# A change to a kernel

A Trainium2 kernel in Tile. Each change is traced through the code before it is run; then its result is given, and at the end why.

## The kernel

This version passes the check below. Parts that the changes do not touch are left out, as marked.

~~~python
from contextlib import ExitStack
import concourse.bass as bass
import concourse.tile as tile
from concourse import mybir
from concourse._compat import with_exitstack
F32 = mybir.dt.float32
BF = mybir.dt.bfloat16
I32 = mybir.dt.int32
AF = mybir.ActivationFunctionType
ALU = mybir.AluOpType
AX = mybir.AxisListType
PSUM = bass.MemoryType.PSUM
DRAM = bass.MemoryType.DRAM
HEADS = 8
DIM = 16
SCALE = 0.25
EPS = 1e-5
SLOPE = 0.1
FAR = 1e30
@with_exitstack
def general_path(ctx: ExitStack, tc: tile.TileContext, x, src, dst, edge_attr,
                              edge_weight, Wq, bq, Wk, bk, Wv, bv, Wo, bo, lam, out):
    nc = tc.nc
    N, F = x.shape
    E = src.shape[0]
    P = 128
    NH = -(-N // P)
    NREST = N - (NH - 1) * P
    NPART, NFIN = 14, 7
    assert F == P and NH % NPART == 0 and NH % NFIN == 0
    J = E // P
    EREST = E - J * P
    B = 4
    assert J % B == 0 and 0 < EREST < P
    C = 16
# ... lines 36 to 38 left out
    R = 32
    LOG, ATT, DST = 24, 24, 25
    consts = ctx.enter_context(tc.tile_pool(name="consts", bufs=1))
    dram = ctx.enter_context(tc.tile_pool(name="dram", bufs=1, space=DRAM))
# ... lines 43 to 45 left out
    jp = consts.tile([P, P], I32, name="jp")
    nc.gpsimd.iota(jp, pattern=[[1, P]], base=0, channel_multiplier=-1)
    ident = consts.tile([P, P], F32, name="ident")
    nc.vector.tensor_scalar(ident, jp, 0.0, None, op0=ALU.is_equal)
# ... lines 50 to 52 left out
    nc.vector.tensor_scalar(ident_hi, ident, float(P), None, op0=ALU.mult)
    earlier = consts.tile([P, P], F32, name="earlier")
    nc.vector.tensor_scalar(earlier, jp, 0.0, None, op0=ALU.is_lt)
    later = consts.tile([P, P], F32, name="later")
    nc.vector.tensor_scalar(later, jp, 0.0, None, op0=ALU.is_gt)
    slots = consts.tile([P, P], BF, name="slots")
    nc.gpsimd.iota(slots, pattern=[[1, P]], base=0, channel_multiplier=0,
                   allow_small_or_imprecise_dtypes=True)
# ... lines 61 to 72 left out
    for lo in range(0, NH, NPART):
# ... lines 74 to 87 left out
    with tc.tile_pool(name="wload", bufs=2) as wload, \
            tc.tile_pool(name="wps", bufs=2, space=PSUM) as wps:
        for w, to in ((Wq, wqv[:, 0, :]), (Wv, wqv[:, 1, :]), (Wk, wk), (Wo, wo)):
# ... lines 91 to 95 left out
    edges = tc.alloc_tile_pool(name="edges", bufs=1)
# ... lines 97 to 101 left out
    att = edges.tile([P, J + 1], F32, name="att")
# ... lines 103 to 105 left out
    with tc.tile_pool(name="prep", bufs=1) as prep:
        nc.vector.memset(dst_i[:, J:], 0)
        per_edge(dst, dst_i)
        part = prep.tile([P, J + 1], I32, name="part")
# ... lines 110 to 112 left out
        part = prep.tile([P, J + 1], I32, name="part2")
        nc.vector.tensor_single_scalar(part, dst_i, 7, op=ALU.logical_shift_right)
        nc.vector.tensor_copy(hi_b, part)
        per_edge(src, src_i)
        weight = prep.tile([P, J + 1], F32, name="weight")
# ... lines 118 to 122 left out
        blank = prep.tile([P, C * R], F32, name="blank")
# ... lines 124 to 135 left out
    with tc.tile_pool(name="node", bufs=2) as node, \
            tc.tile_pool(name="node_ps", bufs=2, space=PSUM) as node_ps, \
            tc.tile_pool(name="hist", bufs=4) as hist, \
            tc.tile_pool(name="hist_ps", bufs=1, space=PSUM) as hist_ps:
        for lo in range(0, NH, NPART):
# ... lines 141 to 172 left out
        upto = hist.tile([P, NH], F32, name="upto", bufs=1)
        nc.vector.tensor_tensor_scan(upto, degree, zeros, 0.0, op0=ALU.add, op1=ALU.add)
        before_ps = hist_ps.tile([P, 1], F32, name="before_ps")
        nc.tensor.matmul(before_ps, later, upto[:, NH - 1:NH], start=True, stop=True)
        before = hist.tile([P, 1], F32, name="before", bufs=1)
        nc.vector.tensor_copy(before, before_ps)
        nc.vector.tensor_scalar(end, upto, before, None, op0=ALU.add)
        nc.vector.tensor_sub(start, end, degree)
    def to_rows(pool, at, shape, name):
# ... lines 182 to 192 left out
    with tc.tile_pool(name="work", bufs=3) as work, \
            tc.tile_pool(name="tables", bufs=3) as tables, \
            tc.tile_pool(name="edge_ps", bufs=1, space=PSUM) as edge_ps:
        whole = edge_attr[:J * P, :].rearrange("(p j) f -> p j f", p=P)
        table = start
        for j, nb, p in groups:
# ... lines 199 to 225 left out
            at = work.tile([P, 2, B], F32, name="at")
# ... lines 227 to 230 left out
                same = work.tile([P, P], F32, name="same", bufs=2)
# ... lines 232 to 256 left out
            line = work.tile([P, B, R], F32, name="line")
# ... lines 258 to 270 left out
    W = 512
    NB = W // P
    lists = ordered.rearrange("(g s e c) r -> s e g (c r)", g=4, s=NS, e=P)
    kept = states.rearrange("(g s e c) r -> s e g c r", g=4, s=NS, e=P)
    with tc.tile_pool(name="scan", bufs=2) as scan, \
            tc.tile_pool(name="scan_ps", bufs=2, space=PSUM) as scan_ps, \
            tc.tile_pool(name="back_ps", bufs=2, space=PSUM) as back_ps:
        last_d, last_m, last_den, last_num = None, None, None, None
        for s in range(NS):
            ls = scan.tile([P, 4, C, R], F32, name="ls", bufs=3)
            nc.sync.dma_start(ls.rearrange("p g c r -> p g (c r)"), lists[s])
            for c0 in range(0, C, NB):
                logit = scan.tile([P, NB, 4 * R], F32, name="logit")
                weight = scan.tile([P, NB, 4 * R], F32, name="weight")
# ... lines 285 to 289 left out
                l_ps = scan_ps.tile([P, W], F32, name="l_ps")
# ... lines 291 to 308 left out
                far = scan.tile([P, W], F32, name="far")
# ... lines 310 to 314 left out
                keep = scan.tile([P, W], F32, name="keep")
# ... lines 316 to 319 left out
                ew = scan.tile([P, W], F32, name="ew")
                nc.vector.tensor_mul(ew, e, a_ps)
                den = scan.tile([P, W], F32, name="den")
                num = scan.tile([P, W], F32, name="num")
# ... lines 324 to 338 left out
    with tc.tile_pool(name="ends", bufs=1) as ends, \
            tc.tile_pool(name="fin", bufs=2) as fin, \
            tc.tile_pool(name="fin_ps", bufs=2, space=PSUM) as fin_ps:
# ... lines 342 to 344 left out
        some = ends.tile([P, NH], F32, name="some")
        nc.vector.tensor_scalar(some, degree, 0.0, None, op0=ALU.is_gt)
# ... lines 347 to 355 left out
        rows = to_rows(ends, spot, [P, 4, NH], "rows")
        for lo in range(0, NH, NFIN):
            st = fin.tile([P, NFIN, 4, 3 * R], F32, name="st", bufs=3)
# ... lines 359 to 363 left out
            part = slice(lo, lo + NFIN)
# ... lines 365 to 373 left out
            sums = fin.tile([P, 2, NFIN, LOG], F32, name="sums")
# ... lines 375 to 394 left out
            nc.vector.tensor_mul(h.rearrange("p n (h d) -> p (n h) d", d=DIM),
                                 v_sb[:, part, :].rearrange("p n (h d) -> p (n h) d", d=DIM),
                                 score.rearrange("p n h -> p (n h)")[:, :, None]
                                 .to_broadcast([P, NFIN * HEADS, DIM]))
            y = fin.tile([P, NFIN, F], F32, name="y")
            for i in range(0, NFIN, B):
                nb = min(B, NFIN - i)
                h_ps = fin_ps.tile([P, B, P], F32, name="h_ps")
                for b in range(nb):
                    nc.tensor.transpose(h_ps[:, b, :], h[:, i + b, :], ident)
                hT = fin.tile([P, B, P], F32, name="hT")
                nc.scalar.copy(hT[:, :nb], h_ps[:, :nb])
# ... lines 407 to 410 left out
                o = fin.tile([P, B, F], F32, name="o")
                nc.scalar.copy(o[:, :nb], o_ps[:, :nb])
                nc.vector.scalar_tensor_tensor(o[:, :nb], o[:, :nb], SLOPE, o[:, :nb], op0=ALU.mult,
# ... lines 414 to 420 left out
def ordered_path(ctx: ExitStack, tc: tile.TileContext, flag, x, src, dst, edge_attr, edge_weight,
                 Wq, bq, Wk, bk, Wv, bv, Wo, bo, lam, out):
    nc = tc.nc
    N, F = x.shape
    E = src.shape[0]
    P = 128
    NI = -(-N // P)
    NP = P * NI
    BE, JN = 512, 4
    NB = -(-E // BE)
    S = 5
    T = (NB + S - 1) // S
    G = T - 1
    RB = 4
    RW = NB // RB
    RC = RB * BE
    EL = E - (NB - 1) * BE
    assert S * G + 1 == NB and NB % RB == 0 and EL % JN == 0
    W = 42
# ... lines 440 to 445 stand in the diff
    LAST = N // 2 - (NU - 1) * P
    assert NI % 2 == 0 and NU % CU == 0 and N % 2 == 0 and 96 <= LAST < P
# ... lines 448 to 455 stand in the diff
        return t + 2 if len(of) == 1 and t < T else None
    dram = ctx.enter_context(tc.tile_pool(name="dram", bufs=1, space=DRAM))
# ... lines 458 to 466 stand in the diff
    ident = consts.tile([P, P], F32, name="ident")
    nc.vector.tensor_scalar(ident, jp, 0.0, None, op0=ALU.is_equal)
    third = consts.tile([P, 1], F32, name="third")
    threes = consts.tile([P, W], F32, name="threes")
    nc.gpsimd.iota(threes, pattern=[[3, W]], base=0, channel_multiplier=-1,
                   allow_small_or_imprecise_dtypes=True)
    nc.vector.tensor_scalar(threes, threes, 0.0, None, op0=ALU.is_le)
    nc.vector.tensor_reduce(third, threes, AX.X, ALU.add)
    before = consts.tile([P, 1], F32, name="before")
# ... lines 476 to 490 stand in the diff
    b3 = consts.tile([3, 3, F], BF, name="b3")
    bv3, bk3, bo3 = [b3[:, i, None, :].to_broadcast([3, JN, F]) for i in range(3)]
# ... lines 493 to 501 stand in the diff
    for to in ends_t:
# ... lines 503 to 508 stand in the diff
    load = edges.enter_context(tc.tile_pool(name="load", bufs=2))
    pinned = {}
    def pin(inst):
        engine = str(inst.ins.engine)
        if engine in pinned:
            tc.add_manual_dep(inst.ins, pinned[engine], mybir.DependencyInfo(
                mybir.DependencyClass.NoSync, mybir.DependencyReason.DATA), reason="in order")
        pinned[engine] = inst.ins.name
        return inst
    def rows_in(to, t, q):
        top, cut = (RW - 1) * RC, 96
        pin(q.dma_start(to[0:cut, :], t[:cut * RC].rearrange("(r c) -> r c", c=RC)))
        pin(q.dma_start(to[cut:RW - 1, :], t[cut * RC:top].rearrange("(r c) -> r c", c=RC)))
        pin(q.dma_start(to[RW - 1:RW, :E - top], t[None, top:E]))
    qqs, st, eas, behind, base_v = {}, {}, {}, {}, {}
    def block_rows(t):
        lo = t if t < G else t - 1
        return lo, slice(0, S * G) if t < G else slice(1, S * G + 1)
    def fetch(t):
        if t >= T:
            return
        at, part = block_rows(t)
# ... lines 531 to 543 stand in the diff
        win = st[t]["win"] = load.tile([K3, S, F], BF, name="win")
        for s in range(S):
            pin(nc.sync.dma_start(win[:, s, :], q3_table[bass.ds(base_v[t][s] * 3, K3), :]))
    def fetch_edges(g):
        if g < S * T:
            ea = load.tile([P, JN * F], F32, name="ea", bufs=EA)
            b0 = (g % S * G + g // S) * BE
            n = min(BE, E - b0)
            if n < BE:
# ... lines 553 to 556 left out
    def gather(g):
        if g < S * T:
            qq = gath.tile([P, JN, 2, F], F32, name="qq")
            for j in range(JN):
                rows = pin(nc.gpsimd.indirect_dma_start(
                    out=qq[:, j, 0, :], out_offset=None, in_=q_table,
                    in_offset=bass.IndirectOffsetOnAxis(
                        ap=src_i[:, g % S * G + g // S, j:j + 1], axis=0)))
                if (g - LOOK, j) in behind:
                    tc.add_manual_dep(rows.ins, behind[g - LOOK, j], mybir.DependencyInfo(
# ... lines 567 to 569 left out
    def units(t, lo, n, c):
        return t[lo * 2 * P:(lo + n) * 2 * P, :].rearrange("(u p k) c -> p u (k c)", p=P, k=2)
    def nodes_in(to, lo, n, q):
        to = to.rearrange("p (u k) f -> p u (k f)", k=2)
# ... lines 574 to 578 left out
        pin(q.dma_start(to[:, :full, :], units(x, lo, full, F)))
    with tc.tile_pool(name="prep", bufs=1) as prep, \
            tc.tile_pool(name="node", bufs=2) as node, \
            tc.tile_pool(name="prep_ps", bufs=2, space=PSUM) as prep_ps, \
            tc.tile_pool(name="node_ps", bufs=3, space=PSUM) as node_ps:
        lam_sb = prep.tile([RW, 1], F32, name="lam_sb")
        pin(nc.sync.dma_start(lam_sb, lam[None, :].to_broadcast([RW, 1])))
        w_in = prep.tile([P, 4, F], F32, name="w_in")
        pin(nc.sync.dma_start(w_in[:, 0, :], Wq))
        src_r = prep.tile([RW, RC], I32, name="src_r", tag="step")
        nc.gpsimd.memset(src_r[96:, :], 0)
        weight = prep.tile([RW, RC], F32, name="weight")
        nc.gpsimd.memset(weight[96:, :], 1.0)
        dst_r = prep.tile([RW, RC + 2], I32, name="dst_r")
        nc.gpsimd.memset(dst_r[96:, :], N)
        nc.gpsimd.memset(dst_r[:, 0:1], -1)
        xq = prep.tile([P, NI, F], F32, name="xq")
        LOADS = [0, 2, 4] + list(range(CU, NU + 1, CU))
        for lo, hi in zip(LOADS, LOADS[1:]):
            nodes_in(xq[:, 2 * lo:2 * hi, :], lo, hi - lo, nc.sync)
            if lo == 0:
                pin(nc.sync.dma_start(bq_all, bq[None, :].to_broadcast([P, F])))
        rows_in(src_r, src, nc.sync)
        rows_in(weight, edge_weight.rearrange("e o -> (e o)"), nc.sync)
        rows_in(dst_r[:, 1:RC + 1], dst, nc.sync)
        pin(nc.gpsimd.dma_start(dst_r[1:, 0:1], dst[RC - 1:(RW - 1) * RC:RC, None]))
        pin(nc.gpsimd.dma_start(dst_r[:RW - 1, RC + 1:], dst[RC:(RW - 1) * RC + 1:RC, None]))
        b_row = prep.tile([1, 3, F], F32, name="b_row")
        for i, b in enumerate((bv, bk, bo)):
            pin(nc.sync.dma_start(b_row[:, i, :], b[None, :]))
        due = prep.tile([1, T, S], F32, name="due")
        nc.gpsimd.iota(due, pattern=[[RATE, T], [START, S]], base=0, channel_multiplier=0,
# ... lines 611 to 619 stand in the diff
        pin(nc.sync.dma_start(tops[:, T - 1:, S - 1:S], dst[None, E - 1:E, None]))
        for i, w in enumerate((Wv, Wk, Wo)):
            pin(nc.gpsimd.dma_start(w_in[:, i + 1, :], w))
        lam_v = nc.values_load(lam_sb[0:1, 0:1].bitcast(I32))
        with tc.If(lam_v != 0x3F800000):
            nc.gpsimd.tensor_tensor(weight, weight, lam_sb.to_broadcast([RW, RC]), op=ALU.pow)
        def show():
            of = prep.tile([K4, JN, S, W], F32, name="of_f", tag="of", bufs=2)
            nc.gpsimd.iota(of, pattern=[[1, JN], [JN, S], [0, W]], base=1, channel_multiplier=-1,
                           allow_small_or_imprecise_dtypes=True)
            nc.vector.tensor_scalar(shows, of, 0.0, -1.0, op0=ALU.is_equal, op1=ALU.mult)
            nc.gpsimd.iota(of[0:1], pattern=[[0, JN], [0, S], [1, W]], base=1, channel_multiplier=0,
                           allow_small_or_imprecise_dtypes=True)
            nc.vector.tensor_copy(shows[0:1], of[0:1])
        show()
        def turn_edges(of, to, which=range(RB)):
            cols = of.rearrange("r (a p j) -> r a j p", a=RB, j=JN)
            for a in which:
                t_ps = prep_ps.tile([P, JN, RW], F32, name="t_ps")
                for j in range(JN):
                    pin(nc.tensor.transpose(t_ps[:, j, :], cols[:, a, j, :], ident[:RW, :RW]))
                pin(nc.vector.tensor_copy(to[:, a:NB:RB, :], t_ps.rearrange("p j r -> p r j")))
        dst_f = dst_r.bitcast(F32)
# ... lines 643 to 670 stand in the diff
            base_c = prep.tile([RW, RB], F32, name="base_c")
            pin(nc.vector.tensor_copy(base_c, dst_f[:, 1:RC + 1:BE]))
            for a in range(RB):
                part = rel[:, a * BE:(a + 1) * BE]
                pin(nc.vector.tensor_scalar(part, part, base_c[:, a:a + 1], 1.0, op0=ALU.subtract,
                                            op1=ALU.add))
            rel_b = got["rel_b"] = of_tile().rearrange("r (a e) -> r a e", a=RB)
# ... lines 678 to 699 stand in the diff
            pin(nc.scalar.copy(to, w_ps))
        def turn_ws():
            for i, to in ((1, wv), (2, wk), (3, wo)):
                turn_w(i, to)
        def biases():
            terms = prep.tile([1, 3, 3, F], BF, name="terms", tag="terms")
            rest = prep.tile([1, 3, F], F32, name="rest")
            pin(nc.vector.tensor_copy(terms[:, 0], b_row))
            pin(nc.vector.tensor_sub(rest, b_row, terms[:, 0]))
            pin(nc.vector.tensor_copy(terms[:, 1], rest))
            pin(nc.vector.tensor_sub(terms[:, 2], rest, terms[:, 1]))
            for i in range(3):
                pin(nc.sync.dma_start(b3[i:i + 1], terms[:, i]))
        def statistics(lo, hi):
# ... lines 714 to 722 left out
            pin(nc.vector.scalar_tensor_tensor(apart, apart, F / 4.0, apart, op0=ALU.mult,
                                               op1=ALU.mult))
            pin(nc.vector.tensor_add(sq, sq, apart))
            return lo, hi, total, sq
        def scale(lo, hi, total, sq):
            of = inv[:, lo:hi]
            pin(nc.scalar.activation(of, sq, AF.Sqrt, bias=eps, scale=1.0 / F))
            pin(nc.vector.reciprocal(of, of))
            pin(nc.vector.scalar_tensor_tensor(shift[:, lo:hi], total, -0.5, of, op0=ALU.mult,
                                               op1=ALU.mult))
        GN = -(-NI // JN)
# ... lines 734 to 736 left out
        def rectify(g):
            for i in tiles_of(g):
                pin(nc.scalar.activation(xq[:, i, :], xq[:, i, :], AF.Relu, bias=shift[:, i:i + 1],
                                         scale=inv[:, i:i + 1]))
# ... lines 741 to 759 left out
        def terms_q(g):
            if g < GN:
# ... lines 762 to 765 left out
                pin(nc.scalar.copy(q3[:, :, 0, :], q))
                pin(nc.vector.tensor_sub(q, q, q3[:, :, 0, :]))
            if g > 0:
# ... lines 769 to 771 left out
                pin(nc.scalar.copy(q3[:, :, 1, :], q))
# ... lines 773 to 781 left out
        def measure(upto):
            while parts and parts[0][0] < (upto + 1) * JN:
                measured.append(statistics(*parts.pop(0)))
        def ready(upto):
            while measured and measured[0][0] < (upto + 1) * JN:
                scale(*measured.pop(0))
        measure(1)
        ready(1)
        for g in range(-2, GN):
            if g + 2 < GN:
                rectify(g + 2)
            if 0 <= g + 1 < GN:
# ... lines 794 to 799 left out
                side[g]()
            if 9 <= g < 9 + AHEAD:
                fetch_edges(g - 9)
        for g in range(LOOK):
            gather(g)
        edges_4()
        for g in range(GN + 1):
# ... lines 807 to 816 stand in the diff
        nc.vector.tensor_scalar(found[:, 0:1], found[:, 0:1], 0.0, None, op0=ALU.is_lt)
        base_f = prep.tile([1, T, S], F32, name="base_f", tag="terms")
# ... lines 819 to 824 stand in the diff
        halo = prep.tile([1, 8], F32, name="halo")
        nc.vector.tensor_tensor(halo[:, 1:S], base_f[:, 0, 1:S], base_f[:, 1, 1:S], op=ALU.is_equal)
        nc.vector.tensor_reduce(found[:, 2:3], halo[:, 1:S], AX.X, ALU.max)
        nc.vector.tensor_sub(halo[:, 0:S - 2], base_f[:, 1, 2:S], base_f[:, 0, 1:S - 1])
        nc.vector.tensor_scalar(halo[:, 0:S - 2], halo[:, 0:S - 2], float(W) - 0.5, None, op0=ALU.is_lt)
        nc.vector.tensor_reduce(found[:, 3:4], halo[:, 0:S - 2], AX.X, ALU.max)
        far = top_f
        nc.vector.tensor_sub(far, base_f, due)
        nc.vector.tensor_reduce(found[:, 4:5], far, AX.XY, ALU.min)
# ... lines 834 to 842 stand in the diff
        if u < NU - 1:
            pin(nc.sync.dma_start(to, units(x, u, 1, F)[:, 0, :]))
        else:
            pin(nc.gpsimd.memset(to[96:, :], 0.0))
            pin(nc.sync.dma_start(to[:LAST, :],
                                  x[u * UN:, :].rearrange("(p k) f -> p (k f)", k=2)))
    class Nodes:
        def __init__(self, of):
            self.of = of
            self.n = 2 * len(of)
            self.h = self.hT = None
        def load_x(self, to=None):
            self.x = fin.tile([P, JN, F], F32, name="x_in", bufs=5) if to is None else to
# ... lines 856 to 872 stand in the diff
            for b in range(lo, min(hi, self.n)):
                n = 2 * self.of[b // 2] + b % 2
                pin(nc.scalar.activation(self.h[:, b, :], self.x[:, b, :], AF.Relu,
                                         bias=shift[:, n:n + 1], scale=inv[:, n:n + 1]))
        def add_sums(self):
            for ab, more in self.more:
# ... lines 879 to 885 stand in the diff
            score = self.score = fin.tile([P, JN, HEADS], F32, name="score")
            pin(nc.vector.tensor_add(score[:, :n], num[:, :, 0:HEADS], num[:, :, HEADS:2 * HEADS]))
            pin(nc.vector.tensor_add(score[:, :n], score[:, :n], num[:, :, 2 * HEADS:]))
        def turn(self, to):
            for b in range(self.n):
                pin(nc.tensor.transpose(to[:, b, :], self.h[:, b, :], ident))
            if self.hT is None:
                self.hT = fin.tile([P, JN, P], F32, name="hT")
            pin(nc.scalar.copy(self.hT[:, :self.n], to[:, :self.n]))
# ... lines 895 to 902 left out
        def weigh(self, to):
            pin(nc.vector.tensor_mul(
# ... lines 905 to 907 left out
                .to_broadcast([P, self.n * HEADS, DIM])))
        def project_o(self, to):
# ... lines 910 to 913 left out
            pin(nc.scalar.activation(o, to[:, :n], AF.Copy, scale=SLOPE))
# ... lines 915 to 919 left out
        def store(self):
            for i, u in enumerate(self.of):
                y = self.x[:, 2 * i:2 * i + 2, :].rearrange("p k f -> p (k f)")
                if u < NU - 1:
                    pin(nc.sync.dma_start(units(out, u, 1, F)[:, 0, :], y))
                else:
                    pin(nc.sync.dma_start(out[u * UN:, :].rearrange("(p k) f -> p (k f)", k=2),
                                          y[:LAST, :]))
    pairs, todo = {}, sorted((stored_at(u), u) for u in range(NU) if stored_at(u) is not None)
    for t in range(0, T - 1, 2):
        if len(todo) > 1 and todo[1][0] <= t:
            pairs[t] = Nodes([todo.pop(0)[1], todo.pop(0)[1]])
    rest = [u for _, u in todo] + [u for u in range(NU) if stored_at(u) is None]
    rest = [Nodes(rest[i:i + 2]) for i in range(0, len(rest), 2)]
    with tc.tile_pool(name="work", bufs=2) as work, \
            tc.tile_pool(name="scan", bufs=2) as scan, \
            tc.tile_pool(name="ps", bufs=1, space=PSUM) as ps:
        ks, eTs, qds, ohs, lTs = {}, {}, {}, {}, {}
        end = S * T
        def one_hots(g):
            if g < end:
                oh = ohs[g] = work.tile([K3, BE], BF, name="oh", bufs=5)
                d = st[g // S]["relb"][:, g % S, :]
                pin(nc.scalar.activation(d, d, AF.Abs, bias=before[:K3]))
                pin(nc.scalar.activation(oh, d, AF.Relu, bias=1.0, scale=-1.0))
        def turn(g):
            eT_ps = ps.tile([P, JN, P], F32, name="eT_ps", bufs=1)
            for j in range(JN):
                pin(nc.tensor.transpose(eT_ps[:, j, :], eas[g][:, j * F:(j + 1) * F], ident))
            eT = work.tile([P, JN, P], F32, name="eT", bufs=3)
            pin(nc.scalar.copy(eT, eT_ps))
            eTs[g] = eT
            del eas[g]
        def project(g):
# ... lines 954 to 959 left out
            del eTs[g]
        def spread_q(g):
            s, d = g % S, st[g // S]
            qd_ps = ps.tile([P, JN, F], F32, name="qd_ps", bufs=2)
            for j in range(JN):
                pin(nc.tensor.matmul(qd_ps[:, j, :], ohs[g][:, j * P:(j + 1) * P],
                                     d["win"][:, s, :], start=(j == 0), stop=(j == JN - 1)))
            pin(nc.scalar.copy(qqs[g][:, :, 1, :], qd_ps))
            qds[g] = qd_ps
            del ohs[g]
# ... lines 970 to 976 stand in the diff
                                     ks[g][:, :, None, :].to_broadcast([P, JN, 2, F])))
            pin(nc.vector.tensor_reduce(lTs[t][:, :, s, :],
                                        prod.rearrange("p j i (h d) -> p j (i h) d", d=DIM), AX.X,
                                        ALU.add))
            del ks[g], qds[g], qqs[g]
        last = {}
# ... lines 983 to 1040 stand in the diff
            for i in range(0, JN, 2):
                d = small([P, 2, S, W], "d_ps")
                pin(nc.tensor.matmul(d.rearrange("p j s w -> p (j s w)"), ends_t[t % 2],
                                     shows[:, i:i + 2].rearrange("k j s w -> k (j s w)"),
# ... lines 1045 to 1059 stand in the diff
            w_ps = small([3 * W, 2, 3, 2 * H3], "w_ps")
            for i, (lo, _) in enumerate(trios):
                for j in range(JN):
                    pin(nc.tensor.matmul(w_ps[:, i].rearrange("p s c -> p (s c)"),
                                         d["sel"][:, j, lo:lo + 3, :].rearrange("p s w -> p (s w)"),
                                         d["back"][:, j, lo:lo + 3].rearrange("p s i c -> p (s i c)"),
                                         start=(i == 0 and j == 0), stop=(i == 1 and j == JN - 1)))
            rows = work.tile([3 * W, 2, 3, 2 * H3], F32, name="rows")
            pin(nc.scalar.copy(rows, w_ps))
            d["rows"] = rows
# ... lines 1070 to 1078 stand in the diff
                f(t)
        def nodes_before(t, s):
            new, old = pairs.get(t - t % 2), pairs.get(t - t % 2 - 2)
            if new and t % 2 == 1 and s == 4:
                new.project_v(small([P, JN, F], "node_ps"))
            if old and t % 2 == 0 and s == 4:
                old.project_o(small([P, JN, F], "node_ps"))
        def nodes_between(t, s):
            new, old = pairs.get(t - t % 2), pairs.get(t - t % 2 - 2)
            even = t % 2 == 0
            if new and even and s == 0:
                new.load_sums()
# ... lines 1091 to 1097 left out
            if new and not even and s == 1:
                new.turn(small([P, JN, P], "node_ps"))
            if new and not even and s == 4:
                new.weigh(new.held)
            if old and even and s == (1 if t < T else 2):
                old.turn(small([P, JN, P], "node_ps"))
# ... lines 1104 to 1106 left out
                old.store()
        starts, holds = (0, 1, 3, 4, 6), ("eT_ps", "k_ps", "k_ps", "qd_ps", "qd_ps")
        assert len(rest) <= len(starts)
        late, turned = {}, {2: (0, 1), 5: (2, 3), 7: (4,)}
        def spare():
            return gath.tile([P, JN, 2, F], F32, name="qq").rearrange("p j i f -> p (j i f)")
        def halves():
            return spare().rearrange("p (i j f) -> i p j f", i=2, j=JN)
# ... lines 1115 to 1122 stand in the diff
                    of.load_x(to)
                if at == begin + 2:
                    of.normalize(0, 4)
                if at == (begin + 3 if r < 4 else LOOK + 3):
                    of.hT = late[r]
                    of.turn(small([P, JN, P], "node_ps"))
                if at == LOOK + (3, 4, 7, 7, 7)[r]:
                    of.held = ps.tile([P, JN, F], F32, name=holds[r], bufs=1 if r == 0 else 2)
# ... lines 1131 to 1142 left out
        for g in range(end + 2 * S):
            s, t = g % S, g // S
            nodes_before(t, s)
            if g < end:
                gather(g + LOOK)
# ... lines 1148 to 1150 left out
                behind[g + 1, 0] = pinned[products]
                project(g + 1)
                behind[g + 1, 1] = pinned[products]
            if g + 2 < end:
                turn(g + 2)
                behind[g + 1, 2] = pinned[products]
            if g < end:
                logits(g)
# ... lines 1159 to 1177 stand in the diff
            begin_rest(g - (end - LOOK))
# ... lines 1179 to 1189 stand in the diff
            if r < len(rest):
                rest[r].scores()
                rest[r].weigh(rest[r].held)
            if 0 <= r - 1 < len(rest):
                rest[r - 1].turn(small([P, JN, P], "node_ps"))
            if 0 <= r - 2:
                rest[r - 2].project_o(small([P, JN, F], "node_ps"))
                rest[r - 2].add_x(nc.gpsimd)
                rest[r - 2].store()
@with_exitstack
def kernel_body(ctx: ExitStack, tc: tile.TileContext, x, src, dst, edge_attr,
                              edge_weight, Wq, bq, Wk, bk, Wv, bv, Wo, bo, lam, out):
    nc = tc.nc
    given = (x, src, dst, edge_attr, edge_weight, Wq, bq, Wk, bk, Wv, bv, Wo, bo, lam, out)
    flags = ctx.enter_context(tc.tile_pool(name="flags", bufs=1))
    flag = flags.tile([1, 1], I32, name="flag")
    ordered_path(tc, flag, *given)
    other = nc.values_load(flag[0:1, 0:1], min_val=0, max_val=1)
    with tc.If(other != 0):
        general_path(tc, *given)
_INS = ['x', 'src', 'dst', 'edge_attr_128', 'edge_weight1', 'L0_gnn_Wq', 'L0_gnn_bq', 'L0_gnn_Wk',
        'L0_gnn_bk', 'L0_gnn_Wv', 'L0_gnn_bv', 'L0_gnn_Wo', 'L0_gnn_bo', 'L0_gnn_lam']
_OUTS = [((12500, 128), 'float32')]
def kernel(**inputs):
# ... lines 1214 to 1220 left out
    for name in _INS:
        a = _np.ascontiguousarray(inputs[name])
        arrays[f"in_{name}_dram"] = a
        args.append(nc.dram_tensor(f"in_{name}_dram", a.shape, _mybir.dt.from_np(a.dtype), kind="ExternalInput").ap())
    for i, (shape, dtype) in enumerate(_OUTS):
        dt = _mybir.dt.from_np(_np.dtype(dtype))
        args.append(nc.dram_tensor(f"out_{i}_dram", shape, dt, kind="ExternalOutput").ap())
# ... lines 1228 to 1230 left out
    got = tuple(r.results[0][f"out_{i}_dram"] for i in range(len(_OUTS)))
    return got[0]
~~~

## The check

Each version is built for the chip and then run in the instruction-level simulator with its race detector on. The run must end, and the outputs must be finite and agree with the reference within bounds. A version can fail by a data race, a semaphore race, a deadlock, NaN or inf, wrong values, a read of memory that it has not written, or a refusal by the build. The simulator fills memory that was never written with NaN and refuses most reads of bytes that still belong to an earlier tile. Tile gives a tile its slot at its first write; tiles of one tag take their slots in the order in which the code first writes them, while other ready work may be reordered; a deadlock over slots is found when the kernel is built.

## Change 1, to the kernel above

~~~diff
--- before.py
+++ after.py
@@ -440,6 +440,7 @@
     K3 = 3 * W
     H3 = 3 * HEADS
     R = S * H3
+    HEAD = 64
     NU, CU = NI // 2, 7
     CH = 2 * CU
     UN = 2 * P
@@ -448,8 +449,8 @@
     START, RATE, NEAR = round(G * BE * N / E), BE * N // E, 90
     def parts_of(u):
         return [s for s in range(S)
-                if (s == 0 or START * s + RATE - NEAR < UN * (u + 1))
-                and (s == S - 1 or UN * u < START * (s + 1) + RATE + NEAR)]
+                if (s == 0 or START * s - NEAR < UN * (u + 1))
+                and (s == S - 1 or UN * u <= START * (s + 1) + NEAR)]
     def stored_at(u):
         of = parts_of(u)
         t = -(-(UN * (u + 1) + NEAR - START * of[0]) // RATE)
@@ -458,9 +459,8 @@
     q_table = dram.tile([NP, F], F32, name="q_table")
     q3_table = dram.tile([3 * NP, F], BF, name="q3_table")
     rel_d = dram.tile([NB, BE], BF, name="rel_d")
-    ends_d = dram.tile([NB, JN, P], BF, name="ends_d")
-    fa_d = dram.tile([NB, 4, BE], BF, name="fa_d")
-    sums = [dram.tile([NP, 2 * H3], F32, name=f"sums{i}") for i in range(S)]
+    far_d = dram.tile([NB * BE + JN], BF, name="far_d")
+    sums = [dram.tile([NP, 2, 2 * H3], F32, name=f"sums{i}") for i in range(S)]
     consts = ctx.enter_context(tc.tile_pool(name="consts", bufs=1))
     jp = consts.tile([P, P], I32, name="jp")
     nc.gpsimd.iota(jp, pattern=[[1, P]], base=0, channel_multiplier=-1)
@@ -476,15 +476,6 @@
     nc.vector.tensor_scalar(before, third, -1.0, None, op0=ALU.mult)
     ones3 = consts.tile([3, P], BF, name="ones3")
     nc.vector.memset(ones3, 1.0)
-    spread = consts.tile([4 * S, 2, R], BF, name="spread")
-    mine = consts.tile([4 * S, S, H3], F32, name="mine")
-    nc.gpsimd.iota(mine, pattern=[[4, S], [0, H3]], base=0, channel_multiplier=-1,
-                   allow_small_or_imprecise_dtypes=True)
-    mine = mine.rearrange("p s c -> p (s c)")
-    nc.vector.tensor_scalar(spread[:, 0, :], mine, 0.0, None, op0=ALU.is_equal)
-    nc.vector.tensor_scalar(mine, mine, 2.0, None, op0=ALU.add)
-    nc.vector.tensor_tensor(mine, mine, mine, op=ALU.mult)
-    nc.vector.tensor_scalar(spread[:, 1, :], mine, 1.5, None, op0=ALU.is_le)
     eps = consts.tile([P, 1], F32, name="eps")
     nc.vector.memset(eps, EPS)
     wq, wv, wk, wo = [consts.tile([P, F], F32, name=n) for n in ("wq", "wv", "wk", "wo")]
@@ -493,9 +484,10 @@
     bq_all = consts.tile([P, F], F32, name="bq_all")
     inv = consts.tile([P, NI], F32, name="inv")
     shift = consts.tile([P, NI], F32, name="shift")
-    blank = consts.tile([P, 2 * 2 * H3], F32, name="blank")
+    blank = jp.bitcast(F32)[:, :2 * 2 * H3]
     nc.vector.memset(blank, 0.0)
     src_i = consts.tile([P, NB, JN], I32, name="src_i")
+    att_t = consts.tile([P, NB, JN], F32, name="att_t")
     K4 = 1 + S * JN
     shows = consts.tile([K4, JN, S, W], BF, name="shows")
     ends_t = [consts.tile([K4, P], BF, name=f"ends_t{i}") for i in range(2)]
@@ -503,6 +495,7 @@
         nc.vector.memset(to[0:1, :], 1.0)
     bases = consts.tile([1, T, S], I32, name="bases")
     tops = consts.tile([1, T, S], I32, name="tops")
+    heads = consts.tile([1, T, S], I32, name="heads")
     LOOK, QQ, AHEAD, EA = 9, 11, 6, 7
     edges = ctx.enter_context(ExitStack())
     gath = edges.enter_context(tc.tile_pool(name="gath", bufs=QQ))
@@ -531,13 +524,15 @@
         relb = load.tile([K3, S, BE], BF, name="relb")
         pin(nc.sync.dma_start(relb, rel_d[part].rearrange("(s b) e -> s b e", b=G)
                               [None, :, at, :].to_broadcast([K3, S, BE])))
-        fa = load.tile([4 * S, BE], BF, name="fa", bufs=4)
+        far = load.tile([R, BE + 1], BF, name="far", bufs=4)
         for s in range(S):
-            pin(nc.sync.dma_start(fa[4 * s:4 * s + 4], fa_d[s * G + t]))
+            lo = (s * G + t) * BE
+            pin(nc.sync.dma_start(far[s * H3:(s + 1) * H3, :],
+                                  far_d[None, lo:lo + BE + 1].to_broadcast([H3, BE + 1])))
         _, base_v[t] = nc.values_load_multi_w_load_instructions(
             bases[0:1, t, 0:S], engines=[mybir.EngineType.SP], min_val=0, max_val=N - 1,
             skip_runtime_bounds_check_because="the indices of nodes are below N")
-        st[t] = dict(relb=relb, fa=fa)
+        st[t] = dict(relb=relb, far=far)
     def fetch_rows(t):
         if t >= T:
             return
@@ -611,9 +606,13 @@
                        allow_small_or_imprecise_dtypes=True)
         nc.vector.memset(bases, 0)
         nc.vector.memset(tops, 0)
+        nc.vector.memset(heads, N)
         for s in range(S):
             at = s * G * BE
             pin(nc.sync.dma_start(bases[:, :, s:s + 1], dst[None, at:at + G * BE + 1:BE, None]))
+            n = min(T, (E - at - HEAD) // BE + 1)
+            pin(nc.sync.dma_start(heads[:, :n, s:s + 1],
+                                  dst[None, at + HEAD - 1:at + (n - 1) * BE + HEAD:BE, None]))
             n = min(T, (E - at) // BE)
             pin(nc.sync.dma_start(tops[:, :n, s:s + 1],
                                   dst[None, at + BE - 1:at + (n - 1) * BE + BE:BE, None]))
@@ -643,28 +642,17 @@
         src_f = src_r.bitcast(F32)
         rel = dst_f[:, 1:RC + 1]
         got = {}
-        def fa_out(c, of):
-            pin(nc.sync.dma_start(fa_d.rearrange("(r a) c e -> c r a e", a=RB)[c],
-                                  of.rearrange("r (a e) -> r a e", a=RB)))
         def of_tile():
             return prep.tile([P, RC], BF, name="of", bufs=2)[:RW]
         def edges_0():
             pin(nc.gpsimd.tensor_copy(src_f, src_r))
-            got["weights"] = [of_tile(), of_tile()]
-            for of in got["weights"]:
-                pin(nc.gpsimd.tensor_copy(of, weight))
-                pin(nc.gpsimd.tensor_sub(weight, weight, of))
             pin(nc.gpsimd.tensor_copy(dst_f, dst_r))
         def edges_1():
             turn_edges(src_f, src_i)
             step = got["step"] = prep.tile([RW, RC + 1], F32, name="step", tag="step")
             pin(nc.gpsimd.tensor_sub(step, dst_f[:, 1:], dst_f[:, :RC + 1]))
         def edges_2():
-            for c, of in enumerate(got["weights"]):
-                fa_out(c + 1, of)
-            of = of_tile()
-            pin(nc.gpsimd.tensor_copy(of, weight))
-            fa_out(3, of)
+            turn_edges(weight, att_t)
         def edges_3():
             of = got["cuts"] = of_tile()
             pin(nc.gpsimd.tensor_scalar(of, got["step"][:, :RC], 0.0, -FAR, op0=ALU.is_gt, op1=ALU.mult))
@@ -678,22 +666,12 @@
             pin(nc.gpsimd.tensor_copy(rel_b.rearrange("r a (j p) -> r a j p", j=JN),
                                       rel.rearrange("r (a p j) -> r a j p", a=RB, j=JN)))
         def edges_4():
-            fa_out(0, got["cuts"])
+            pin(nc.sync.dma_start(far_d[:NB * BE].rearrange("(r c) -> r c", c=RC), got["cuts"]))
+            pin(nc.sync.dma_start(far_d[None, NB * BE:], got["cuts"][0:1, 0:JN]))
             pin(nc.sync.dma_start(rel_d.rearrange("(r a) e -> r a e", a=RB), got["rel_b"]))
-        def edges_5(i):
-            step = got["step"]
-            last = step[:, 1:]
-            if i == 0:
-                bad = got["bad"] = prep.tile([RW, 1], F32, name="bad")
-                pin(nc.vector.tensor_reduce(bad, step[:, :RC], AX.X, ALU.min))
-            elif i == 1:
-                pin(nc.vector.scalar_tensor_tensor(last, last, 0.0, rel, op0=ALU.is_gt,
-                                                   op1=ALU.mult))
-            elif i == 2:
-                ends = of_tile().rearrange("r (a e) -> r a e", a=RB)
-                pin(nc.vector.tensor_copy(ends.rearrange("r a (j p) -> r a j p", j=JN),
-                                          last.rearrange("r (a p j) -> r a j p", a=RB, j=JN)))
-                pin(nc.sync.dma_start(ends_d.rearrange("(r a) j p -> r a (j p)", a=RB), ends))
+        def edges_5():
+            bad = got["bad"] = prep.tile([RW, 1], F32, name="bad")
+            pin(nc.vector.tensor_reduce(bad, got["step"][:, :RC], AX.X, ALU.min))
         def turn_w(i, to):
             w_ps = prep_ps.tile([P, F], F32, name="t_ps")
             pin(nc.tensor.transpose(w_ps, w_in[:, i, :], ident))
@@ -807,10 +785,10 @@
             terms_q(g)
             if g == 3:
                 fetch(0)
-            if g % 3 == 2:
-                edges_5(g // 3)
+            if g == 2:
+                edges_5()
         bad = got["bad"]
-        found = prep.tile([1, 7], F32, name="found")
+        found = prep.tile([1, 8], F32, name="found")
         bad_ps = prep_ps.tile([1, P], F32, name="t_ps")
         pin(nc.tensor.transpose(bad_ps[:, :RW], bad, ident[:RW, :RW]))
         nc.vector.tensor_reduce(found[:, 0:1], bad_ps[:, :RW], AX.X, ALU.min)
@@ -819,6 +797,11 @@
         pin(nc.vector.tensor_copy(base_f, bases))
         top_f = tops.bitcast(F32)
         pin(nc.vector.tensor_copy(top_f, tops))
+        head_f = heads.bitcast(F32)
+        pin(nc.vector.tensor_copy(head_f, heads))
+        nc.vector.tensor_sub(head_f[:, 1:], head_f[:, 1:], top_f[:, :T - 1])
+        nc.vector.tensor_reduce(found[:, 6:7], head_f[:, 1:].rearrange("o t s -> o (t s)"), AX.X, ALU.min)
+        nc.vector.tensor_scalar(found[:, 6:7], found[:, 6:7], 0.5, None, op0=ALU.is_lt)
         nc.vector.tensor_sub(top_f, top_f, base_f)
         nc.vector.tensor_reduce(found[:, 1:2], top_f.rearrange("o t s -> o (t s)"), AX.X, ALU.max)
         nc.vector.tensor_scalar(found[:, 1:2], found[:, 1:2], float(W) - 0.5, None, op0=ALU.is_gt)
@@ -834,9 +817,8 @@
         nc.vector.tensor_scalar(found[:, 4:5], found[:, 4:5], -float(NEAR), None, op0=ALU.is_lt)
         nc.vector.tensor_reduce(found[:, 5:6], far[:, 0:2], AX.XY, ALU.max)
         nc.vector.tensor_scalar(found[:, 5:6], found[:, 5:6], float(NEAR), None, op0=ALU.is_gt)
-        nc.vector.tensor_reduce(found[:, 6:7], found[:, 0:6], AX.X, ALU.max)
-        nc.vector.tensor_copy(flag, found[:, 6:7])
-    assert GN // 3 >= 3
+        nc.vector.tensor_reduce(found[:, 7:8], found[:, 0:7], AX.X, ALU.max)
+        nc.vector.tensor_copy(flag, found[:, 7:8])
     fin = ctx.enter_context(tc.tile_pool(name="fin", bufs=2))
     def unit_in(to, u):
         to = to.rearrange("p k f -> p (k f)")
@@ -856,17 +838,17 @@
             for i, u in enumerate(self.of):
                 unit_in(self.x[:, 2 * i:2 * i + 2, :], u)
         def load_sums(self, to=None, more=None):
-            self.ab = fin.tile([P, JN, 2 * H3], F32, name="ab", bufs=3) if to is None else to
+            self.ab = fin.tile([P, JN, 2, 2 * H3], F32, name="ab", bufs=3) if to is None else to
             self.more = []
             for i, u in enumerate(self.of):
                 both = slice(2 * i, 2 * i + 2)
                 of = parts_of(u)
-                pin(nc.sync.dma_start(self.ab[:, both, :], units(sums[of[0]], u, 1, 2 * H3)
-                                      [:, 0, :].rearrange("p (k c) -> p k c", k=2)))
+                def rows(s):
+                    return (sums[s][u * UN:(u + 1) * UN].rearrange("(p k) i c -> p k (i c)", p=P))
+                pin(nc.sync.dma_start(self.ab[:, both].rearrange("p k i c -> p k (i c)"), rows(of[0])))
                 if len(of) > 1:
-                    pin(nc.scalar.dma_start(more[:, both, :], units(sums[of[1]], u, 1, 2 * H3)
-                                            [:, 0, :].rearrange("p (k c) -> p k c", k=2)))
-                    self.more.append((self.ab[:, both, :], more[:, both, :]))
+                    pin(nc.scalar.dma_start(more[:, both].rearrange("p k i c -> p k (i c)"), rows(of[1])))
+                    self.more.append((self.ab[:, both], more[:, both]))
         def normalize(self, lo, hi):
             if lo == 0 and self.h is None:
                 self.h = fin.tile([P, JN, F], F32, name="h", bufs=4)
@@ -879,7 +861,8 @@
                 pin(nc.gpsimd.tensor_add(ab, ab, more))
         def scores(self):
             n = self.n
-            den, num = self.ab[:, :n, 0:H3], self.ab[:, :n, H3:]
+            pin(nc.vector.tensor_add(self.ab[:, :n, 0, :], self.ab[:, :n, 0, :], self.ab[:, :n, 1, :]))
+            den, num = self.ab[:, :n, 0, 0:H3], self.ab[:, :n, 0, H3:]
             pin(nc.vector.tensor_scalar(den, den, 1e-30, None, op0=ALU.max))
             pin(nc.vector.reciprocal(den, den))
             pin(nc.vector.tensor_mul(num, num, den))
@@ -970,7 +953,7 @@
         def logits(g):
             s, t = g % S, g // S
             if s == 0:
-                lTs[t] = scan.tile([P, JN, S, H3], F32, name="lT")
+                lTs[t] = scan.tile([P, JN, S, H3], F32, name="lT", bufs=4)
             prod = work.tile([P, JN, 3, F], F32, name="prod")
             pin(nc.vector.tensor_mul(prod[:, :, 2, :], qqs[g][:, :, 0, :], qds[g]))
             pin(nc.vector.tensor_mul(prod[:, :, 0:2, :], qqs[g],
@@ -983,58 +966,49 @@
         def small(shape, name):
             return ps.tile(shape, F32, name=name, tag="small", bufs=3)
         def turn_logits(t):
-            l_ps = small([R, JN, P], "l_ps")
+            l_ps = small([R, P, JN], "l_ps")
             for j in range(JN):
-                pin(nc.tensor.transpose(l_ps[:, j, :], lTs[t][:, j].rearrange("p s c -> p (s c)"),
+                pin(nc.tensor.transpose(l_ps[:, :, j], lTs[t][:, j].rearrange("p s c -> p (s c)"),
                                         ident))
-            l = scan.tile([R, BE + 1], F32, name="l")
-            if t == 0:
-                nc.vector.memset(l[:, 0:1], 0.0)
-            else:
-                pin(nc.scalar.copy(l[:, 0:1], last["l"]))
-            pin(nc.scalar.copy(l[:, 1:].rearrange("r (p j) -> r j p", j=JN), l_ps))
-            far_ps = small([R, BE], "far_ps")
-            pin(nc.tensor.matmul(far_ps, spread[:, 0, :], st[t]["fa"], start=True, stop=True))
-            last["l"] = l[:, BE:]
-            st[t].update(l=l, far=far_ps)
-            del lTs[t]
-        def scan_max(t):
+            st[t]["l"] = l_ps
+        def scan_on(t):
             d = st[t]
-            u = scan.tile([R, BE], F32, name="u")
-            pin(nc.vector.tensor_tensor_scan(u, d["l"][:, :BE], d["far"], last.get("u", -FAR),
-                                             op0=ALU.max, op1=ALU.add))
-            gap = scan.tile([R, BE], F32, name="gap")
-            pin(nc.vector.tensor_sub(gap, u, d["l"][:, 1:]))
+            u = d["u"] = scan.tile([R, BE], F32, name="u", bufs=3)
+            pin(nc.vector.tensor_tensor_scan(u, d["far"][:, :BE], d["l"].rearrange("r p j -> r (p j)"),
+                                             last.get("u", -FAR), op0=ALU.add, op1=ALU.max))
             last["u"] = u[:, BE - 1:]
-            d["gap"] = gap
+            if t > 0:
+                head = st[t - 1]["head"] = scan.tile([R, HEAD], F32, name="head")
+                pin(nc.vector.tensor_tensor_scan(head[:, ::-1], d["far"][:, HEAD:0:-1],
+                                                 u[:, HEAD - 1::-1], -FAR, op0=ALU.add, op1=ALU.max))
+        def scan_back(t):
+            d = st[t]
+            m = d["m"] = scan.tile([R, BE], F32, name="m")
+            pin(nc.vector.tensor_tensor_scan(m[:, ::-1], d["far"][:, BE:0:-1], d["u"][:, ::-1],
+                                             d["head"][:, 0:1] if t < T - 1 else -FAR,
+                                             op0=ALU.add, op1=ALU.max))
+        def turn_max(t):
+            d = st[t]
+            m_ps = d["mT"] = small([P, JN, R], "m_ps")
+            for j in range(JN):
+                pin(nc.tensor.transpose(m_ps[:, j, :], d["m"][:, j:BE:JN], ident[:R, :R]))
         def powers(t):
             d = st[t]
-            up = scan.tile([R, BE], F32, name="up")
-            down = scan.tile([R, BE], F32, name="down")
-            att_ps = small([R, BE], "att_ps")
-            pin(nc.tensor.matmul(att_ps, spread[:, 1, :], d["fa"], start=True, stop=True))
-            pin(nc.scalar.activation(up, d["gap"], AF.Relu))
-            pin(nc.scalar.activation(down, d["gap"], AF.Relu, scale=-1.0))
-            e = up
-            keep = small([R, BE], "keep")
-            pin(nc.scalar.activation(e, up, AF.Exp, scale=-SCALE))
-            pin(nc.scalar.activation(keep, down, AF.Exp, scale=-SCALE))
-            d.update(e=e, keep=keep, att=att_ps)
-        def scan_sums(t):
-            d = st[t]
-            ew = scan.tile([R, BE], F32, name="ew")
-            pin(nc.vector.tensor_mul(ew, d["e"], d["att"]))
-            d["nd"] = []
-            for i, of in enumerate((d["e"], ew)):
-                to = scan.tile([R, BE], F32, name=f"sum{i}")
-                pin(nc.vector.tensor_tensor_scan(to, d["keep"], of, last.get(i, 0.0), op0=ALU.mult,
-                                                 op1=ALU.add))
-                last[i] = to[:, BE - 1:]
-                d["nd"].append(to)
+            back = d["back"] = work.tile([P, JN, S, 2, H3], F32, name="back")
+            e = back[:, :, :, 0, :]
+            pin(nc.vector.tensor_sub(e, lTs[t], d["mT"].rearrange("p j (s c) -> p j s c", s=S)))
+            pin(nc.scalar.activation(e, e, AF.Exp, scale=SCALE))
+            del lTs[t]
+        def weigh_powers(t):
+            at, part = block_rows(t)
+            att = att_t[:, part, :].rearrange("p (s b) j -> p j s b", b=G)[:, :, :, at:at + 1]
+            back = st[t]["back"]
+            pin(nc.vector.tensor_mul(back[:, :, :, 1, :], back[:, :, :, 0, :],
+                                     att.to_broadcast([P, JN, S, H3])))
         def select(t):
             at, part = block_rows(t)
             ends = ends_t[t % 2]
-            pin(nc.sync.dma_start(ends[1:, :], ends_d[part].rearrange("(s b) j p -> s b j p", b=G)
+            pin(nc.sync.dma_start(ends[1:, :], rel_d[part].rearrange("(s b) (j p) -> s b j p", b=G, j=JN)
                                   [:, at, :, :]))
         def show_ends(t):
             sel = st[t]["sel"] = work.tile([P, JN, S, W], F32, name="sel")
@@ -1045,15 +1019,6 @@
                                      start=True, stop=True))
                 pin(nc.scalar.activation(sel[:, i:i + 2], d, AF.Abs))
             pin(nc.scalar.activation(sel, sel, AF.Relu, bias=1.0, scale=-1.0))
-        def turn_sums(t):
-            d = st[t]
-            back = work.tile([P, JN, S, 2, H3], F32, name="back")
-            for i in range(2):
-                b_ps = small([P, JN, R], "b_ps")
-                for j in range(JN):
-                    pin(nc.tensor.transpose(b_ps[:, j, :], d["nd"][i][:, j:BE:JN], ident[:R, :R]))
-                pin(nc.scalar.copy(back[:, :, :, i, :], b_ps.rearrange("p j (s c) -> p j s c", s=S)))
-            d["back"] = back
         trios = [(0, (0, 1, 2)), (S - 3, (1, 2))]
         def to_rows(t):
             d = st[t]
@@ -1070,9 +1035,12 @@
         def put_rows(t):
             for i, (lo, own) in enumerate(trios):
                 for k in own:
-                    if lo + k == 0 or t > 0:
-                        pin(nc.sync.dma_start(sums[lo + k][bass.ds(base_v[t][lo + k], W), :],
-                                              st[t]["rows"][k * W:(k + 1) * W, i, k, :]))
+                    s = lo + k
+                    first = 1 if t == 0 and s > 0 else 0
+                    upto = 1 if t == T - 1 and s < S - 1 else W
+                    pin(nc.sync.dma_start(
+                        sums[s][first:NP][bass.ds(base_v[t][s], upto - first), t % 2, :],
+                        st[t]["rows"][k * W + first:k * W + upto, i, k, :]))
             del st[t], base_v[t]
         def later(f, t):
             if 0 <= t < T:
@@ -1115,8 +1083,6 @@
         def begin_rest(at):
             if at in turned:
                 late.update(zip(turned[at], halves()))
-            if at in (LOOK - 1, LOOK):
-                late[at - LOOK] = spare()
             for r, (of, begin) in enumerate(zip(rest, starts)):
                 if at == begin:
                     to, of.h = halves()
@@ -1159,19 +1125,20 @@
             one_hots(g + 3)
             if s == 0:
                 later(turn_logits, t - 1)
-                later(turn_sums, t - 2)
+                later(scan_on, t - 1)
+                later(select, t - 2)
             elif s == 1:
-                later(scan_max, t - 1)
+                later(scan_back, t - 2)
             elif s == 2:
-                later(powers, t - 1)
-                later(to_rows, t - 2)
+                later(turn_max, t - 2)
+                later(powers, t - 2)
             elif s == 3:
-                later(select, t - 1)
-                later(scan_sums, t - 1)
+                later(show_ends, t - 2)
+                later(weigh_powers, t - 2)
                 fetch(t + 2)
                 fetch_rows(t + 2)
             else:
-                later(show_ends, t - 1)
+                later(to_rows, t - 2)
                 later(put_rows, t - 2)
             behind[g + 1, 3] = pinned[products]
             nodes_between(t, s)
@@ -1179,11 +1146,12 @@
             if g < S:
                 of = [u for u in range(NU) if g in parts_of(u)]
                 pin(nc.scalar.dma_start(
-                    units(sums[g], of[0], len(of), 2 * H3),
-                    blank[:, None, :].to_broadcast([P, len(of), 2 * 2 * H3])))
+                    sums[g][of[0] * UN:(of[0] + len(of)) * UN].rearrange(
+                        "(n p) i c -> p n (i c)", p=P),
+                    blank[:, None, :].to_broadcast([P, 2 * len(of), 2 * 2 * H3])))
+        ends_ab = [scan.tile([P, len(rest), JN, 2, 2 * H3], F32, name=f"ends_ab{i}", bufs=1) for i in range(2)]
         for r, of in enumerate(rest):
-            of.load_sums(*[late[k][:, r * JN * 2 * H3:(r + 1) * JN * 2 * H3].rearrange(
-                "p (j c) -> p j c", j=JN) for k in (-1, 0)])
+            of.load_sums(*[to[:, r] for to in ends_ab])
         for of in rest:
             of.add_sums()
         for r in range(len(rest) + 2):
~~~

### Trace

1. Hunks in order.
- `HEAD = 64`; `parts_of` bounds lose RATE.
- `ends_d`, `fa_d` go; `far_d` (1-D) enters; `sums` gain a parity axis of 2.
- `spread`, `mine` go; `blank` becomes a view of `jp`; `att_t`, `heads` enter `consts`.
- `fetch` loads `far` [R, BE+1], bufs 4.
- `heads` is loaded. `edges_0`, `edges_2` and `edges_5` shrink; `edges_2` turns weights into `att_t`. `found` grows to 8.
- `load_sums` and `scores` follow the parity axis; `lT` gets bufs 4.
- The forward max, backward max and exp stages replace the running sums; `turn_sums` goes; `select` reads `rel_d`.
- `put_rows` writes parity `t % 2`; the stage schedule moves; blanking changes; `ends_ab` replaces two spares.

2. Sizes. N=12500 gives NI=98, NU=49, NP=12544, UN=256. E is not printed. The asserts `S * G + 1 == NB`, `NB % RB == 0`, `EL % JN == 0` and the `96:` memsets fit E=212500: NB=416, G=83, T=84, EL=20, RW=104, RATE=30, START=2500. That value is an inference used for the numbers below. R=120, K4=21.

3. `parts_of`: does `assert len(rest) <= len(starts)` still hold? Double units: boundary 2500 gives 9, 10; 5000 gives 19; 7500 gives 28, 29; 10000 gives 38, 39. Unit 48 has t at or above T. That makes 8 without a store time. The 41 others sort up to 82 (u8, u47) and 84 (u18); 40 of them pair by t=82, so `rest` is 9 units in 5 Nodes. The bound holds exactly.

4. `far_d` bounds. The largest read starts at 415*512=212480 and ends at 212993; the tensor has 212996. The tail is written by `far_d[None, NB * BE:]` from `cuts[0:1, 0:JN]`, and the body by the `(r c)` store of RW*RC = 212992 elements. No byte read is unwritten. Whether a 1-D DRAM tile is accepted, the Trainium skill does not say; 1-D DRAM tensors such as `dst` are sliced the same way.

5. `blank` over `jp`: is `jp` read after the memset? The printed readers end with `ident`, which precedes it. The view is 96 of 128 columns, matching (i c)=2*48. The destination `"(n p) i c -> p n (i c)"` has n=2*len(of); the source is [P, 2*len, 96]. Shapes agree.

6. `heads` for s=4: E-at=42516, n=(42452)//512+1=83, and the slice from at+63 to at+42496 yields 83. Slot 83 keeps N from the memset. For s<4, n=84. `head_f - top_f` runs before `top_f` is overwritten by the subtraction of `base_f`. `found[:, 6:7]` is written before the max over 0:7. All seven columns have a writer.

7. Prep stages. `edges_2` transposes `weight` into `att_t[p, b, j]`, the layout of `src_i`. The list `side` is in left-out lines, but the names edges_0 to edges_4 still exist. `of_tile` now serves only `cuts` and `rel_b` beside `of_f`, with two slots; `cuts` is last read in `edges_4`. `edges_5` runs at g==2 and reads `step`, which is no longer altered.

8. Forward scan: `far[:, :BE]` added to the state, then max with logits. A new segment adds -1e30, so u restarts at l. Carry `last["u"]` is an SBUF [R,1]. Inputs are one SBUF tensor and one PSUM tensor, which satisfies the Trainium skill's PSUM page: a VectorE instruction takes at most one tensor from PSUM. `l_ps` [120,128,4] fills one 2 KiB bank; the strided transposes `l_ps[:, :, j]` are fp32, so the half-word pairing rule does not touch them. Flattening (p j) gives edge order.

9. Backward scan: m[i]=max(m[i+1]+far[i+1], u[i]). `far[:, BE:0:-1]` gives 512..1 and `u[:, ::-1]` gives 511..0. `head` uses far 64..1 with u 63..0, both 64 long. Is a 64-edge lookahead enough? The flag column requires the 64th edge of block t to exceed the top of block t-1, so the spanning node ends inside it; otherwise the general path runs. At t=83, `d["head"]` is not read. At t=82, time 84, `scan_on(83)` at s==0 creates it before s==1.
 Negative-step slices are new to the printed code; the Trainium skill allows step -1 streams, and no line shows the AP refusing them.

10. Buffer lives. At time t, s==3: `far` t-2 was last read at s==1, so t-1..t+2 are four, matching bufs 4. `lT` holds t, t-1, t-2 of 4 slots. `u` holds t-1, t-2 of 3. `small` slots are each read soon after being written: l_ps by `scan_on`, m_ps by `powers`. PSUM stays at 1+2+2+3=8 banks.

11. `powers`: `tensor_sub(e, lTs[t], mT)` has one PSUM input, and l at most m keeps exp at or below 1. `weigh_powers` broadcasts att over H3, with three free dims like the existing `ks` broadcast. `select` reads rel in (j p) order, written by `rel_b`; row 1+4s+j matches `shows`. The difference is (w+1)-rel, with rel=dst-base+1. It is zero at the right row.

12. `put_rows`: do windows of equal parity destroy data? Block t+2 starts at a node above top_t by the head check, so it overwrites only zeros of block t. Rows between windows rely on blanking at g<5, while the first put is at t=2. At t=0, s>0, the first row is skipped; region s-1 writes it at t=83 with `upto=1`. Base at most 12499 plus 42 is 12541, below 12544. The ordering of dynamic-offset DMAs is generated by Tile.

13. Loads. `stored_at` is t+2, while `put_rows(t-1)` is issued at time t+1, s==4, before it. `rest` loads follow the loop. `ends_ab[:, r]` is [P,4,2,48]; the one-unit Node uses only :n. The two spares under `late` keys -1 and 0 are no longer needed, and `turned` still sets 0..4.

14. Space in the main phase, bytes per partition: consts with `flag` 26368, gath 45056, load 31360, fin 27392, work 44352 (with a two-slot k tile assumed), scan 33792 (`ends_ab` 15360). Sum 208320, against about 212,800 usable. A two-slot `o` tile in left-out lines would make 212416, still inside. In the prep phase the printed tiles give about 195000 and the `node` tiles are left out, so that total cannot be formed. Margin is thin but no printed overflow appears.

15. Weighing: indices, parity coverage, max propagation and slot lives close. The riskiest new access is the parity write into `sums`, closed by `found[:, 6:7]` with the `blank` store. Remaining risk is a build refusal over space, the 1-D DRAM tile or reversed slices. The forecast is a pass.

Verdict before the run: it passes the check (chance of passing: 72 in 100).

### Result

The version passed the check. It also gave the right result on a Trainium2 chip.

## Why change 1 passed

A near version deadlocked:

~~~text
DeadlockException: Deadlock detected!
Tile lT_1838 (needed by I-1842, InstTensorReduce from kernel.py::961) is waiting for a slot of tag 'lT' (without tag= or offset=, a tile's tag is its name) of pool 'scan' (bufs=2); all of that tag's slots are held by lT_1364, lT_1600.
Tile qd_ps_1914 (needed by I-1915, InstMatmult from kernel.py::948) is waiting for a slot of tag 'qd_ps' (without tag= or offset=, a tile's tag is its name) of pool 'ps' (bufs=2); all of that tag's slots are held by qd_ps_1819, qd_ps_1871.
[cut]
~~~

From that version to this one:

~~~diff
--- before.py
+++ after.py
@@ -954,5 +954,5 @@
             s, t = g % S, g // S
             if s == 0:
-                lTs[t] = scan.tile([P, JN, S, H3], F32, name="lT")
+                lTs[t] = scan.tile([P, JN, S, H3], F32, name="lT", bufs=4)
             prod = work.tile([P, JN, 3, F], F32, name="prod")
             pin(nc.vector.tensor_mul(prod[:, :, 2, :], qqs[g][:, :, 0, :], qds[g]))
@@ -1148,6 +1148,6 @@
                 pin(nc.scalar.dma_start(
                     sums[g][of[0] * UN:(of[0] + len(of)) * UN].rearrange(
-                        "(u p k) i c -> p u k (i c)", p=P, k=2),
-                    blank[:, None, None, :].to_broadcast([P, len(of), 2, 2 * 2 * H3])))
+                        "(n p) i c -> p n (i c)", p=P),
+                    blank[:, None, :].to_broadcast([P, 2 * len(of), 2 * 2 * H3])))
         ends_ab = [scan.tile([P, len(rest), JN, 2, 2 * H3], F32, name=f"ends_ab{i}", bufs=1) for i in range(2)]
         for r, of in enumerate(rest):
~~~

The change lengthens the life of each `lT` tile, and that is where the near version broke. `powers(t)` now reads the logits themselves: `nc.vector.tensor_sub(e, lTs[t], d["mT"]...)`, and it runs through `later(powers, t - 2)` at `s == 2`. But `logits(g)` allocates and first writes `lTs[t]` at `s == 0` of the same t, ahead of that call.

So at the first write of `lTs[2]`, `lTs[0]` and `lTs[1]` are both unread by `powers`: three tiles are live. Both writer and reader are pinned VectorE instructions, so the reader cannot move ahead of the writer.

The near version lacked `bufs=4` and took the pool's 2. Its message shows this: `lT_1838`, needed by I-1842, an InstTensorReduce, waits while `lT_1364` and `lT_1600` hold all slots. These are likely t = 2, 0 and 1. The `qd_ps_1914` wait is likely a consequence, since `logits` also reads `qd_ps`.

The deciding rule comes from the message: a tile waits until a slot of its tag is released. With `bufs=4` the three live tiles fit, one slot spare, at 1920 bytes a slot. The blanking rewrite also differs between the two versions, but no tile in the printed message belongs to it.

The trace in hindsight. Step 10 decided it: "`lT` holds t, t-1, t-2 of 4 slots" is exactly the count that two slots could not meet, though the step does not draw out the pinned order behind it, and the last step ranks the `sums` write as riskiest instead.

Step 6 is false in "to at+42496": with n = 83, `at + (n - 1) * BE + HEAD` is at + 41984 + 64 = at+42048; the count of 83 still holds.

Steps 2 to 4, 6, 9, 12 and 14 rest on numbers from an inferred E. Step 14 assumed the k tile and guessed at `o`. The result settles that the space fits and that the 1-D `far_d` and the reversed slices are accepted.

To carry over. When a change makes a later stage read a tile again, count the tiles of its tag live at the next first write, in the pinned order of the engine, and compare with `bufs`.
